# A change to a kernel

A Trainium2 kernel in raw Bass. Each change is traced through the code before it is run; then its result is given, and at the end why.

## The inputs

From the reference program:

~~~python
kernel_name = 'mk_gnn_resnorm_d2_gnn_r8_a955d6'
~~~

The reference program's inputs, by name, type and shape:

~~~text
x: float32 [1250, 768]
src: int32 [20000]
dst: int32 [20000]
L0_gnn_W1: float32 [768, 768]
L0_gnn_a_src1: float32 [8, 96]
L0_gnn_a_dst1: float32 [8, 96]
L0_gnn_b1: float32 [768]
L0_gnn_W2: float32 [768, 768]
L0_gnn_a_src2: float32 [1, 768]
L0_gnn_a_dst2: float32 [1, 768]
L0_gnn_b2: float32 [768]
L1_gnn_W1: float32 [768, 2048]
L1_gnn_a1_src: float32 [4, 512]
L1_gnn_a1_dst: float32 [4, 512]
L1_gnn_b1: float32 [2048]
L1_gnn_W2: float32 [2048, 768]
L1_gnn_a2_src: float32 [1, 768]
L1_gnn_a2_dst: float32 [1, 768]
L1_gnn_b2: float32 [768]
~~~

## The kernel

This version passes the check below. Parts that the changes do not touch are left out, as marked.

~~~python
from contextlib import ExitStack
import concourse.bass as bass
from concourse import mybir
from concourse.alu_op_type import AluOpType as ALU
ACT = mybir.ActivationFunctionType
AX = mybir.AxisListType
F32 = mybir.dt.float32
F16 = mybir.dt.float16
BF16 = mybir.dt.bfloat16
I32 = mybir.dt.int32
U16 = mybir.dt.uint16
BIG = 1e30
SLOPE = 0.2
W_SCALE = 64.0
def gnn_kernel(nc, x, src, dst, w1_0, as1_0, ad1_0, b1_0, w2_0, as2_0, ad2_0, b2_0,
               w1_1, as1_1, ad1_1, b1_1, w2_1, as2_1, ad2_1, b2_1, out):
    N, F = x.shape
    E = src.shape[0]
    P = 125
    T = N // P
    KF = F // 128
    HA, CA = as1_0.shape
    HB, CB = as1_1.shape
    KB = HB * CB // 128
    CC = CB // 128
    FH = F // 2
    PIECES = [(0, 500), (500, 375), (875, 375)]
    HALVES = [(0, FH + 1), (FH + 1, FH)]
    G0, G1, G2, GH = HA, HA + 1, HA + 1 + HB, HA + HB + 2
    FULL, REST = E // 128, E % 128
    assert N == T * P and FULL < 256 and F == 6 * 128
    as_rows = nc.dram_tensor("as_rows", (GH, N), F32, kind="Internal").ap()
    p_rows = nc.dram_tensor("p_rows", (GH, 2, N), F32, kind="Internal").ap()
    h1s_0 = nc.dram_tensor("h1s_0", (T, CA, HA, 2, P), F16, kind="Internal").ap()
    h1s_1 = nc.dram_tensor("h1s_1", (T, 128, KB, 2, P), F16, kind="Internal").ap()
    w2a_s = nc.dram_tensor("w2a_s", (CA, HA, 2, F), F16, kind="Internal").ap()
    w1b_s = nc.dram_tensor("w1b_s", (HB, 128, KF, 2, CB), F16, kind="Internal").ap()
    w2b_s = nc.dram_tensor("w2b_s", (128, KB, 2, F), F16, kind="Internal").ap()
    x1 = nc.dram_tensor("x1", (N, F), F32, kind="Internal").ap()
    x1t = nc.dram_tensor("x1t", (T, 128, 2 * KF * P), F16, kind="Internal").ap()
    with ExitStack() as ctx:
        def sb(name, shape, dt):
            return ctx.enter_context(nc.sbuf_tensor(name, shape, dt))
        def sem(name):
            return ctx.enter_context(nc.semaphore(name))
        PS = ctx.enter_context(nc.psum_tensor("PS", [128, 8, 512], F32))
        counts = sb("counts", [128, T, N], U16)
        nomask = sb("nomask", [128, T, N], BF16)
        hreg = sb("hreg", [128, T * 8 * 128], F32)
        areg = sb("areg", [128, T * N], F32)
        ring = sb("ring", [128, 4, N], F32)
        p_b = sb("p_b", [128, 2, N], F32)
        wbuf = sb("wbuf", [128, KF * 2 * CB], F16)
        stage = sb("stage", [128, 2, 512], F32)
        arow1 = sb("arow1", [128, 2, CB], F32)
        xt = sb("xt", [128, 2, 2, KF, P], F16)
        zb = sb("zb", [128, N], F32)
        hl_out = sb("hl_out", [128, 2, N], F16)
        ident = sb("ident", [128, 128], F32)
        no_ident = sb("no_ident", [128, P], BF16)
        al_src = sb("al_src", [128, GH, T], F32)
        al_dst = sb("al_dst", [128, GH, T], F32)
        mx = sb("mx", [128, T], F32)
        pcol = sb("pcol", [128, 2, T], F32)
        mcol = sb("mcol", [128, T], F32)
        al_low = sb("al_low", [128, 2, T], F32)
        al_rest = sb("al_rest", [128, 2, T], F32)
# ... lines 68 to 74 stand in the diff
        stats = sb("stats", [128, 2, 6], F32)
        aggr = sb("aggr", [128, 2], F32)
        rstd = sb("rstd", [128, 2], F32)
        zcol = sb("zcol", [128, 1], F32)
        h16 = hreg[:, :].bitcast(F16)
        GRP = 4
        STEPS_MAX = 256 // GRP
        a16 = areg[:, :].bitcast(F16)
        at = KF * 2 * F
        oh_src = a16[:, at:at + 2 * GRP * N].rearrange("p (r n) -> p r n", n=N)
        at += 2 * GRP * N
        oh_dst = a16[:, at:at + 2 * GRP * P].rearrange("p (r n) -> p r n", n=P)
        at += 2 * GRP * P
        node_iota = a16[:, at:at + N]
        zeros = a16[:, at + N:at + N + 500]
        ct = areg[:, T * N - N:T * N]
        assert (at + N + 500) // 2 <= T * N - N
# ... lines 92 to 108 left out
        ahl = a16[:, 0:2 * T * N].rearrange("p (l t n) -> p l t n", l=2, t=T)
# ... lines 110 to 117 left out
        as_0 = wf[:, 2 * F:2 * F + N]
# ... lines 119 to 123 left out
        h1t_a = [r16[0:CA, 4000 * s:4000 * s + HA * 2 * P].rearrange("p (k l n) -> p k l n", k=HA, l=2)
# ... lines 125 to 128 left out
        junk_lin = zb[:, :].bitcast(BF16)[:, 0:2 * F].rearrange("p (a n) -> p a n", a=2)
        junk_head = hl_out[:, 1, 0:2 * CB].bitcast(BF16).rearrange("p (a n) -> p a n", a=2)
        s_fill = sem("s_fill")
        s_const = sem("s_const")
# ... lines 133 to 164 left out
        alt_used = sem("alt_used")
        row_stored = sem("row_stored")
        asb_in = sem("asb_in")
        pb_in = sem("pb_in")
        m_done = sem("m_done")
        mt_done = sem("mt_done")
        mt_used = sem("mt_used")
        m_stored = sem("m_stored")
        sub_done = sem("sub_done")
        exp_done = sem("exp_done")
        mul_done = sem("mul_done")
        hi_done = sem("hi_done")
        lo_done = sem("lo_done")
# ... lines 178 to 183 stand in the diff
        chunk_done = sem("chunk_done")
        v_done = sem("v_done")
        e_done = sem("e_done")
        relu_free = sem("relu_free")
        u_done = sem("u_done")
        uh_done = sem("uh_done")
        ul_done = sem("ul_done")
        h1_stored = sem("h1_stored")
        h1t_in = [sem(f"h1t_in{i}") for i in range(2)]
        xt_in = [sem(f"xt_in{i}") for i in range(2)]
        o_done = sem("o_done")
# ... lines 195 to 206 left out
        D0, D1, D2, D3 = 0, T, 2 * T, 2 * T + HB * T
        HL = {G0: 0, **{G1 + k: 1 + k for k in range(HB)}, G2: HB + 1}
        NW0 = KF * 2
        JOBS = [(CA, FH, w2_0[k * CA:(k + 1) * CA, i * FH:(i + 1) * FH], w2a_s[:, k, :, i * FH:(i + 1) * FH])
                for k in range(HA) for i in range(2)]
        N_EARLY = len(JOBS)
        JOBS += [(128, CB, w1_1[j * 128:(j + 1) * 128, k * CB:(k + 1) * CB], w1b_s[k, :, j])
                 for k in range(HB) for j in range(KF)]
# ... lines 215 to 217 left out
        EARLY = [range(N_EARLY * t // T, N_EARLY * (t + 1) // T) for t in range(T)]
        LATE = [range(N_EARLY + (len(JOBS) - N_EARLY) * t // (2 * T), N_EARLY + (len(JOBS) - N_EARLY) * (t + 1) // (2 * T))
                for t in range(2 * T)]
        wsp = hl_out[:, :, 0:1024].rearrange("p s (l n) -> p s l n", l=2)
        def pieces():
            return enumerate(PIECES)
        @block.gpsimd
        def _(pool):
            nc.gpsimd.memset(edges, 5000).then_inc(s_fill, 1)
            nc.gpsimd.memset(ident[:], 0.0).then_inc(s_fill, 1)
# ... lines 228 to 234 stand in the diff
                           allow_small_or_imprecise_dtypes=True).then_inc(s_const, 1)
            nc.gpsimd.iota(pair_row[:, 0, :], [[1, STEPS_MAX], [0, GRP]], base=1, channel_multiplier=0,
                           allow_small_or_imprecise_dtypes=True).then_inc(s_const, 1)
            nc.gpsimd.iota(pair_row[:, 1, :], [[-1, STEPS_MAX], [0, GRP]], base=1000, channel_multiplier=0,
                           allow_small_or_imprecise_dtypes=True).then_inc(s_const, 1)
            nc.gpsimd.iota(tile_edge, [[P, 2]], base=0, channel_multiplier=P,
                           allow_small_or_imprecise_dtypes=True).then_inc(s_const, 1)
            pool.wait_ge(s_fill, 2)
            nc.gpsimd.affine_select(out=ident[:], in_=ident[:], compare_op=ALU.not_equal, fill=1.0,
                                    base=0, pattern=[[-1, 128]], channel_multiplier=1).then_inc(s_const, 1)
# ... lines 245 to 250 left out
            def split_io(jobs):
                for m in jobs:
                    rows, w, ap, _ = JOBS[m]
                    pool.wait_ge(w_lo, NW0 + m - 1)
                    pool.dma_start(stage[0:rows, m % 2, 0:w], ap).then_inc(w_in[m % 2], 16)
                    if m not in (0, N_EARLY):
                        store_split(m - 1)
                    if m in (N_EARLY - 1, len(JOBS) - 1):
                        store_split(m)
            def store_split(m):
                rows, w, _, to = JOBS[m]
                pool.wait_ge(w_lo, NW0 + m + 1)
                pool.dma_start(to, wsp[0:rows, m % 2, :, 0:w]).then_inc(ws_stored[m % 2], 16)
            def arows(n, view, a_s, a_d, used):
                if used:
# ... lines 266 to 278 stand in the diff
            weights(0, [(stage[:, (2 * k + i) % 2, 0:FH], w1_0[k * 128:(k + 1) * 128, i * FH:(i + 1) * FH])
                        for k in range(KF) for i in range(2)])
            for t in range(T):
                if t >= 2:
                    pool.wait_ge(xt_ready, t - 1)
                pool.dma_start(xin0[0:P, t % 2, :], x[t * P:(t + 1) * P, :]).then_inc(x_in[t % 2], 16)
                if t >= 2:
                    split_io(EARLY[t - 2])
# ... lines 287 to 293 stand in the diff
            pool.dma_start(w2a[0:CA], w2a_s).then_inc(w2_in, 16)
            pool.wait_ge(h1_stored, 32 * HA)
            for t in range(T):
                if t >= 2:
                    pool.wait_ge(lin_done, D1 + t - 1)
                else:
                    pool.wait_ge(ul_done, HA)
                pool.dma_start(h1t_a[t % 2], h1s_0[t]).then_inc(h1t_in[t % 2], 16)
                split_io(LATE[t])
            pool.wait_ge(arow_used, 2 * T)
# ... lines 304 to 313 left out
                    pool.wait_ge(x_in_used, T)
                pool.dma_start(arow1[:, 0, :], as1_1[k].partition_broadcast(128)).then_inc(arow_in, 16)
                pool.dma_start(arow1[:, 1, :], ad1_1[k].partition_broadcast(128)).then_inc(arow_in, 16)
                if k == 0:
                    for i in range(2):
                        pool.wait_ge(ws_stored[i], 8 * len(JOBS))
                else:
                    pool.wait_ge(lin_done, D2 + k * T)
                pool.dma_start(wbuf[:, :], w1b_s[k].rearrange("p k l n -> p (k l n)")).then_inc(w1b_in, 16)
            for i in range(2):
# ... lines 324 to 331 stand in the diff
                        pool.wait_ge(lin_done, D2 + n - 1)
# ... lines 333 to 340 stand in the diff
            for t in range(T):
                if t >= 2:
                    pool.wait_ge(lin_done, D3 + t - 1)
                else:
                    pool.wait_ge(ul_done, HA + KB)
                pool.dma_start(h1t_b[t % 2], h1s_1[t]).then_inc(h1t_in[t % 2], 16)
            pool.wait_ge(arow_used, (3 + HB) * T)
            pool.dma_start(b2_b, b2_1.partition_broadcast(128)).then_inc(b_in, 16)
            for i in range(2):
                pool.wait_ge(y_stored[i], 16 * (T // 2))
# ... lines 351 to 355 left out
        def _(sp):
# ... lines 357 to 363 left out
            def store_rows(g, n, nth):
                sp.wait_ge(alt_used, nth + 1)
# ... lines 366 to 368 left out
            def load_as(g):
# ... lines 370 to 373 left out
                elif g == G0:
                    sp.wait_ge(lin_done, D1 + T)
                sp.dma_start((as_0 if g < HA else as_b)[0:P], as_rows[g].partition_broadcast(P)).then_inc(asb_in, 16)
            def row_of_m(g):
                sp.wait_ge(mt_used, g + 1)
# ... lines 379 to 384 left out
            def store_h1(n, scratch, width, chunk):
                sp.wait_ge(uh_done, n + 1)
                sp.dma_start(scratch[:, :, chunk, 0, :].rearrange("t p n -> p t n"),
                             hl_out[0:width, 0, :].rearrange("p (t n) -> p t n", n=P)).then_inc(h1_stored, 16)
                sp.wait_ge(ul_done, n + 1)
                sp.dma_start(scratch[:, :, chunk, 1, :].rearrange("t p n -> p t n"),
                             hl_out[0:width, 1, :].rearrange("p (t n) -> p t n", n=P)).then_inc(h1_stored, 16)
# ... lines 392 to 395 left out
            for g in range(HA + 1):
# ... lines 397 to 400 left out
                if g >= 1:
                    store_h1(g - 1, h1s_0, CA, g - 1)
# ... lines 403 to 414 left out
            for k in range(HB):
                for c in range(CC):
                    n = HA + k * CC + c
                    if c == 2 and k + 1 < HB:
                        load_as(G1 + k + 1)
                        row_of_m(G1 + k + 1)
                    if c == 3 and k + 2 < HB:
                        store_rows(G1 + k + 2, 1, 4 + k)
                    store_h1(n, h1s_1, 128, k * CC + c)
            store_rows(G2, 1, 2 + HB)
            load_as(G2)
            row_of_m(G2)
            for d in range(T):
                sp.wait_ge(y_done, T + d + 1)
                sp.dma_start(out[d * P:(d + 1) * P, :], ytile[0:P, d % 2, :]).then_inc(y_stored[d % 2], 16)
            for i in range(2):
                sp.wait_ge(y_stored[i], 16 * T)
                sp.wait_ge(yt_stored[i], 16 * (T // 2))
# ... lines 433 to 439 stand in the diff
            for a in range(4):
                last = nc.tensor.transpose(PS[0:T, 1, a * 128:(a + 1) * 128], extent_rep[:, a, :], ident[:])
            last.then_inc(edge_turned, 1)
            def turn_counts(b):
                pe.wait_ge(ct_ready, 3 * (b + 1))
                for q in range(3):
                    n = 3 * b + q
                    if n >= 1:
                        pe.wait_ge(cb_free, n)
                    for st in range(4 * q, min(T, 4 * q + 4)):
                        last = nc.tensor.transpose(PS[0:P, 3, (st - 4 * q) * P:(st - 4 * q + 1) * P],
                                                   ct[0:P, st * P:(st + 1) * P], ident[0:P, 0:P])
                    last.then_inc(cb_ready, 1)
            def turn_x(n, tile, pe_wait):
# ... lines 454 to 457 left out
                for k in range(KF):
                    last = nc.tensor.transpose(PS[:, bank + k // 4, (k % 4) * P:(k % 4 + 1) * P],
                                               tile[:, k * 128:(k + 1) * 128], ident[0:P, 0:P])
                last.then_inc(xt_ready, 1)
            def dense(outs, lhs, rhs, chunks):
                for k in range(chunks):
                    for l in range(2):
                        for o, (c, w) in outs:
                            last = nc.tensor.matmul(o, lhs(k, l), rhs(k, 0, c, w), start=k == 0 and l == 0, stop=k == chunks - 1 and l == 1)
                        if l == 0:
                            for o, (c, w) in outs:
                                last = nc.tensor.matmul(o, lhs(k, 0), rhs(k, 1, c, w), start=False,
                                                        stop=False)
                return last
# ... lines 472 to 481 left out
            for b in range(T):
# ... lines 483 to 486 left out
                for q, (c, w) in pieces():
                    nc.tensor.matmul(PS[0:P, q, 0:w], zeros[:, 0:P], zeros[:, 0:w], start=True, stop=False)
                with pe.Fori(lo, hi, 1) as g:
# ... lines 490 to 492 left out
                    for k in range(GRP):
                        for q, (c, w) in pieces():
                            last = nc.tensor.matmul(PS[0:P, q, 0:w], oh_dst[:, slot * GRP + k, :],
                                                    oh_src[:, slot * GRP + k, c:c + w], start=False, stop=False)
                    last.then_inc(oh_free, 1)
                    pe.reg_add(done, done, 1)
                for q, (c, w) in pieces():
                    last = nc.tensor.matmul(PS[0:P, q, 0:w], zeros[:, 0:P], zeros[:, 0:w],
                                            start=False, stop=True)
                last.then_inc(cnt_done, 1)
# ... lines 503 to 506 left out
                if b >= 1:
                    pe.wait_ge(lin_used_a, b)
                dense([(PS[0:P, 6 + i, 0:FH], (i * FH, FH)) for i in range(2)],
                      lambda k, l: xt[:, b % 2, l, k, :], lambda k, l, c, w: w1a[:, k, l, c:c + w],
                      KF).then_inc(lin_done, 1)
                turn_counts(b)
            pe.wait_ge(lin_used_a, T)
            def turn_scores(g, n, nth):
                pe.wait_ge(al_done, nth + 1)
                nc.tensor.transpose(PS[0:n * T, 7, 0:P], al_src[0:P, g:g + n, :].rearrange("p h t -> p (h t)"),
                                    ident[0:P, 0:P]).then_inc(alt_done, 1)
# ... lines 518 to 548 stand in the diff
                    pe.wait_ge(h1t_in[t % 2], 16 * (t // 2 + 1) + (16 * (T // 2) if g == G2 else 0))
                    lin_free(d0 + t)
                    if t < 2:
                        pe.wait_ge(v_done, HA + (KB if g == G2 else 0))
                    b = 2 * (t % 2)
                    dense([(PS[0:P, b + i, 0:FH], (i * FH, FH)) for i in range(2)],
                          lambda k, l: h1t[t % 2][:, k, l, :], lambda k, l, c, w: w2[0:kp, k, l, c:c + w],
                          nk).then_inc(lin_done, 1)
                turn_scores(g, 1, nth)
                turn_m(g)
                pe.wait_ge(lin_used_a, d0 + T)
# ... lines 560 to 562 left out
                def tile(t, d, b, begin, end):
                    for la, lh in ((0, 0), (0, 1), (1, 0)):
                        for i, (c, w) in enumerate(HALVES):
                            last = nc.tensor.matmul(PS[0:P, b + i, 0:w], ahl[0:P, la, t, d * P:(d + 1) * P],
                                                    hl2[0:P, lh, t, c:c + w], start=begin and la + lh == 0,
                                                    stop=end and la == 1)
                    return last
                for t in range(T):
                    pe.wait_ge(lo_done, q0 + t + 1)
                    for d in range(3):
                        last = tile(t, d, 2 * d, t == 0, t == T - 1)
                        if t == T - 1:
                            last.then_inc(o_done, 1)
                for d in range(3, T):
                    pe.wait_ge(o_used, n0 + d - 2)
                    for t in range(T):
                        last = tile(t, d, 2 * (d % 3), t == 0, t == T - 1)
                        if d == T - 1 and t < T - 1:
                            last.then_inc(a_used, 1)
                    last.then_inc(o_done, 1)
# ... lines 583 to 587 left out
            def turn_y(d):
                if d == 0:
                    pe.wait_ge(mt_used, G0 + 1)
                turn_x(T + d, ytile[0:P, d % 2, :], lambda: pe.wait_ge(y_done, d + 1))
            second_layer(G0, 1, D1, CA, HA, h1t_a, w2a)
            def head_features(k):
                pe.wait_ge(w1b_in, 16 * (k + 1))
                if k >= 1:
                    pe.wait_ge(alt_used, 2 + k)
                    pe.wait_ge(mt_used, G1 + k)
                for t in range(T):
# ... lines 599 to 601 left out
                    dense([(PS[0:P, 6 + t % 2, 0:CB], (0, CB))],
# ... lines 603 to 607 left out
            def aggregate_1(k):
                for p in range(5 * k, 5 * k + CC + 1):
                    c1 = p - 5 * k - 1
                    bank = 3 * (p % 2)
                    if k >= 1 or c1 >= 1:
                        if (p - 2) % 5 == 0:
                            pe.wait_ge(zi_done, 3 * (HA + (p - 2) // 5 + 1))
                        else:
                            pe.wait_ge(v_done, HA + (p - 2) // 5 * CC + (p - 2) % 5)
                    for t in range(T):
                        if c1 < 0:
# ... lines 619 to 624 stand in the diff
                            for q, (c, w) in pieces():
                                last = nc.tensor.matmul(PS[:, bank + q, 0:w], lhs, ahl[0:P, l, t, c:c + w],
                                                        start=t == 0 and i == 0, stop=t == T - 1 and i == len(terms) - 1)
                        if c1 == CC - 1 and t < T - 1:
                            last.then_inc(a_used, 1)
                    last.then_inc(z_done if c1 < 0 else chunk_done, 1)
                    if c1 == 1 and k + 1 < HB:
                        turn_m(G1 + k + 1)
            head_features(0)
            turn_m(G1)
            head_features(1)
            for k in range(HB):
                aggregate_1(k)
                if k + 2 < HB:
                    head_features(k + 2)
            second_layer(G2, 2 + HB, D3, 128, KB, h1t_b, w2b)
        def a_free(eng, g, t):
            if g == 0:
                eng.wait_ge(lin_done, T)
            elif g == G0:
                eng.wait_ge(lin_done, D1 + T)
            elif g == G2:
                eng.wait_ge(lin_done, D3 + T)
            elif g <= HA:
                eng.wait_ge(a_used, T * (g - 1) + t + 1)
            else:
                before = T * HA + (T - 1) * HL[g - 1]
                if t < T - 1:
                    eng.wait_ge(a_used, before + t + 1)
                elif g == G1:
                    eng.wait_ge(o_done, T)
                else:
                    eng.wait_ge(chunk_done, CC * (g - G1))
        def out_free(eng, n):
            if n >= 1:
                eng.wait_ge(h1_stored, 32 * n)
            if n in (0, HA):
                for i in range(2):
# ... lines 663 to 669 stand in the diff
                    m = min(T, 4 * q + 4) - 4 * q
                    nc.scalar.activation(counts[0:P, 4 * q:4 * q + m, b * P:(b + 1) * P],
                                         PS[0:P, 3, 0:m * P].rearrange("p (a e) -> p a e", e=P),
                                         ACT.Copy).then_inc(cb_free, 1)
            def split_weights(first, his, stages):
                for i, (hi, st) in enumerate(zip(his, stages)):
                    n = first + i
                    act.wait_ge(w_in[n % 2], 16 * (n // 2 + 1))
                    nc.scalar.activation(hi, st, ACT.Copy, scale=W_SCALE).then_inc(w_hi, 1)
            def split_jobs(jobs):
                for m in jobs:
                    rows, w, _, _ = JOBS[m]
# ... lines 682 to 687 left out
                    nc.scalar.activation(wsp[0:rows, m % 2, 0, 0:w], stage[0:rows, m % 2, 0:w], ACT.Copy,
# ... lines 689 to 691 left out
            def x_high(n):
# ... lines 693 to 696 left out
                elif n >= T + 2:
                    act.wait_ge(yt_stored[n % 2], 16 * ((n - T) // 2))
                bank = 4 if n < T else 6
                nc.scalar.activation(xt[:, n % 2, 0, 0:4, :], PS[:, bank, 0:4 * P].rearrange("p (a e) -> p a e", e=P), ACT.Copy)
                nc.scalar.activation(xt[:, n % 2, 0, 4:6, :], PS[:, bank + 1, 0:2 * P].rearrange("p (a e) -> p a e", e=P),
                                     ACT.Copy).then_inc(xt_hi, 1)
            def scores_out(n, nth):
# ... lines 704 to 706 left out
                nc.scalar.activation(row_out[0:n * T, 0, :], PS[0:n * T, 7, 0:P], ACT.Copy).then_inc(alt_used, 1)
            def m_out(g):
# ... lines 709 to 711 left out
                nc.scalar.activation(row_out[0:2 * T, 1, :], PS[0:2 * T, 7, P:2 * P], ACT.Copy).then_inc(mt_used, 1)
            def weights_of(g, evac=None):
# ... lines 714 to 720 left out
                def high(t):
                    if halves:
                        j = j0 + t
                        act.wait_ge(mul_done, j + 1)
                        a_free(act, g, t)
                        nc.scalar.activation(ahl[0:P, 0, t, :], ring[0:P, 2 + j % 2, :], ACT.Copy).then_inc(hi_done, 1)
                for t in range(T + 1):
                    if t < T:
                        exp(t)
                    if t >= 1:
                        high(t - 1)
                    if t < T and evac:
                        evac(t)
            def sums_out(rows, bank):
# ... lines 735 to 740 stand in the diff
                                     bias=b1[0:width, g:g + 1]).then_inc(relu_free, 1)
                act.wait_ge(relu_free, n + 1)
                nc.scalar.activation(ring[0:width, at, :], ring[0:width, at, :], ACT.Relu,
                                     bias=b1[0:width, g:g + 1]).then_inc(e_done, 1)
            def elu_high(n, width, at):
                act.wait_ge(u_done, n + 1)
                out_free(act, n)
                nc.scalar.activation(hl_out[0:width, 0, :], ring[0:width, at, :], ACT.Identity,
                                     bias=eps_c[0:width, 3:4]).then_inc(uh_done, 1)
            split_weights(0, [w1a[:, k, 0, i * FH:(i + 1) * FH] for k in range(KF) for i in range(2)],
                          [stage[:, i % 2, 0:FH] for i in range(NW0)])
            x_high(0)
            for b in range(T):
# ... lines 754 to 756 left out
                for q, (c, w) in pieces():
                    nc.scalar.activation(ct[0:P, c:c + w], PS[0:P, q, 0:w], ACT.Copy).then_inc(ct_ready, 1)
                for q, (c, w) in pieces():
                    nc.scalar.activation(nomask[0:P, b, c:c + w], PS[0:P, q, 0:w], ACT.Relu,
                                         bias=bigc[0:P], scale=-BIG).then_inc(cnt_free, 1)
                if b + 1 < T:
                    x_high(b + 1)
                act.wait_ge(lin_done, b + 1)
                for i in range(2):
                    last = nc.scalar.activation(h0[0:P, b, 4 * i:4 * i + 4, 0:CA],
                                                PS[0:P, 6 + i, 0:FH].rearrange("p (h c) -> p h c", c=CA),
                                                ACT.Copy, scale=1.0 / W_SCALE)
                last.then_inc(lin_used_a, 1)
                count_blocks(b)
                split_early(b)
# ... lines 772 to 791 stand in the diff
                else:
                    for t in range(T):
                        activate(t)
            def second_layer(g, nth, d0):
                for t in range(T):
                    act.wait_ge(lin_done, d0 + t + 1)
                    b = 2 * (t % 2)
                    nc.scalar.activation(hl2[0:P, 0, t, 0:F].rearrange("p (a n) -> p a n", a=2),
                                         PS[0:P, b:b + 2, 0:FH], ACT.Copy, scale=1.0 / W_SCALE).then_inc(lin_used_a, 1)
                    if g == G0:
# ... lines 802 to 806 left out
                for d in range(T):
                    act.wait_ge(var_done, n0 + d + 1)
                    nc.scalar.activation(rstd[0:P, 0:1], aggr[0:P, 1:2], ACT.Sqrt, bias=eps_c[0:P, 0:1]).then_inc(std_done, 1)
# ... lines 810 to 813 left out
            def head_high(k, t):
                n = D2 + k * T + t
                act.wait_ge(lin_done, n + 1)
                nc.scalar.activation(hh[0:P, k % 2, 0, t, :], PS[0:P, 6 + t % 2, 0:CB], ACT.Copy,
                                     scale=1.0 / W_SCALE).then_inc(lin_used_a, 1)
            for t in range(T):
                head_high(0, t)
            scores_out(1, 2)
            m_out(G1)
            for t in range(T):
                head_high(1, t)
            scores_out(1, 3)
# ... lines 826 to 832 stand in the diff
                        m_out(G1 + k + 1)
                    if c == 3 and k + 1 < HB:
                        if k + 2 < HB:
                            weights_of(G1 + k + 1, lambda t: head_high(k + 2, t))
                            scores_out(1, 4 + k)
                        else:
                            weights_of(G1 + k + 1)
                    elu_exp(n, 128, HA + k * CC + c, 0)
                    elu_high(n, 128, 0)
                    act.wait_ge(ul_done, n + 1)
            second_layer(G2, 2 + HB, D3)
        @block.vector
        def _(dve):
# ... lines 846 to 851 left out
                return (sums[0] - 1) % 2
            def link(ins):
                steps[0] += 1
                ins.then_inc(dve_step, 1)
                dve.wait_ge(dve_step, steps[0])
            dve.wait_ge(s_edges, 96)
            link(nc.vector.tensor_copy(edges_f, edges.rearrange("p a b e -> p (a b) e")))
            nc.vector.tensor_reduce(extent[:, 0:2], edges_f[:, 2:4, :], AX.X, ALU.min)
            link(nc.vector.tensor_reduce(extent[:, 2:4], edges_f[:, 2:4, :], AX.X, ALU.max))
            nc.vector.tensor_copy(extent_rep, extent.unsqueeze(2).to_broadcast([128, 4, T])).then_inc(extent_done, 1)
# ... lines 862 to 868 stand in the diff
            link(nc.vector.scalar_tensor_tensor(out=touch, in0=most, scalar=tile_edge[:, 0:1], in1=touch,
                                                op0=ALU.is_ge, op1=ALU.mult))
            for i in range(2):
                link(nc.vector.tensor_tensor_reduce(out=touch_junk, in0=touch, in1=pair_row[:, i, :], scale=1.0,
                                                    scalar=0.0, op0=ALU.mult, op1=ALU.max,
                                                    accum_out=span_f[:, i:i + 1]))
            link(nc.vector.tensor_scalar(span_f[:, 2:3], span_f[:, 1:2], -1.0, 1000.0, ALU.mult, ALU.add))
            link(nc.vector.tensor_scalar(span_f[:, 2:3], span_f[:, 2:3], STEPS_MAX - 1.0, None, ALU.min))
            link(nc.vector.scalar_tensor_tensor(out=span_f[:, 3:4], in0=span_f[:, 2:3], scalar=1.0,
                                                in1=span_f[:, 0:1], op0=ALU.add, op1=ALU.max))
# ... lines 879 to 882 left out
            def one_hots(b):
                lo = dve.value_load(span[b:b + 1, 0:1], min_val=0, max_val=STEPS_MAX - 1)
                hi = dve.value_load(span[b:b + 1, 1:2], min_val=1, max_val=STEPS_MAX)
                with dve.Fori(lo, hi, 1) as g:
# ... lines 887 to 889 left out
                    for k in range(GRP):
                        nc.vector.tensor_scalar(oh_src[:, slot * GRP + k, :], node_iota,
                                                edge_cols[:, bass.ds(g * GRP + k, 1)], None, ALU.is_equal)
                        last = nc.vector.tensor_scalar(oh_dst[:, slot * GRP + k, :], node_iota[:, b * P:(b + 1) * P],
                                                       edge_cols[:, bass.ds(g * GRP + k + 256, 1)], None,
                                                       ALU.is_equal)
                    last.then_inc(oh_ready, 1)
# ... lines 897 to 902 left out
            def split_jobs(jobs):
                for m in jobs:
                    rows, w, _, _ = JOBS[m]
# ... lines 906 to 908 left out
                    nc.vector.scalar_tensor_tensor(out=wsp[0:rows, m % 2, 1, 0:w], in0=stage[0:rows, m % 2, 0:w],
                                                   scalar=W_SCALE, in1=wsp[0:rows, m % 2, 0, 0:w], op0=ALU.mult,
# ... lines 911 to 913 left out
            def x_low(n):
                dve.wait_ge(xt_hi, n + 1)
                bank = 4 if n < T else 6
                nc.vector.tensor_tensor(xt[:, n % 2, 1, 0:4, :], PS[:, bank, 0:4 * P].rearrange("p (a e) -> p a e", e=P),
                                        xt[:, n % 2, 0, 0:4, :], ALU.subtract)
                nc.vector.tensor_tensor(xt[:, n % 2, 1, 4:6, :], PS[:, bank + 1, 0:2 * P].rearrange("p (a e) -> p a e", e=P),
                                        xt[:, n % 2, 0, 4:6, :], ALU.subtract).then_inc(xt_lo, 1)
            nc.vector.memset(h0[:, :, :, CA:128], 1.0).then_inc(ones_done, 1)
# ... lines 922 to 925 left out
            def scores_0(t):
                dve.wait_ge(lin_used_a, t + 1)
                for i in range(2):
                    link(nc.vector.tensor_tensor(prod[0:P, i, :].rearrange("p (h c) -> p h c", c=CA),
                                                 h0[0:P, t, :, 0:CA],
                                                 arow[0:P, i, :].rearrange("p (h c) -> p h c", c=CA), ALU.mult))
                for i, al in enumerate((al_src, al_dst)):
                    link(nc.vector.tensor_reduce(al[0:P, 0:HA, t],
                                                 prod[0:P, i, :].rearrange("p (h c) -> p h c", c=CA), AX.X, ALU.add))
# ... lines 935 to 965 left out
            def weights_of(g, evac=None):
# ... lines 967 to 991 left out
                        j = j0 + t
                        dve.wait_ge(hi_done, HL[g] * T + t + 1)
                        nc.vector.tensor_tensor(ahl[0:P, 1, t, :], ring[0:P, 2 + j % 2, :], ahl[0:P, 0, t, :],
                                                ALU.subtract).then_inc(lo_done, 1)
                for t in range(T + 2):
                    if t < T:
                        sub(t)
                    if 1 <= t <= T:
                        mul(t - 1)
                    if t >= 2:
# ... lines 1002 to 1007 stand in the diff
                for q, (c, w) in pieces():
                    last = nc.vector.tensor_tensor(ring[0:width, at, c:c + w], PS[0:width, bank + q, 0:w],
                                                   zb[0:width, c:c + w], ALU.mult)
                last.then_inc(v_done, 1)
            def elu_sum(n, width, at):
                dve.wait_ge(e_done, n + 1)
                nc.vector.scalar_tensor_tensor(out=ring[0:width, at, :], in0=ring[0:width, at + 1, :], scalar=1.0,
                                               in1=ring[0:width, at, :], op0=ALU.min, op1=ALU.add).then_inc(u_done, 1)
            def elu_low(n, width, at):
                dve.wait_ge(uh_done, n + 1)
                out_free(dve, n)
                nc.vector.scalar_tensor_tensor(out=hl_out[0:width, 1, :], in0=ring[0:width, at, :], scalar=1.0,
                                               in1=hl_out[0:width, 0, :], op0=ALU.subtract,
                                               op1=ALU.subtract).then_inc(ul_done, 1)
            maxima(0)
            for g in range(HA + 1):
# ... lines 1024 to 1035 stand in the diff
                    weights_of(g, activate if g >= 1 else None)
                else:
                    for t in range(T):
                        activate(t)
            def second_layer(g, nth, d0):
                if g == G2:
                    dve.wait_ge(chunk_done, CC * HB)
                nc.vector.memset(hl2[:, 0, :, F:F + 1], 1.0)
                nc.vector.memset(hl2[:, 1, :, F:F + 1], 0.0)
                dve.wait_ge(arow_in, 64 if g == G0 else 64 + 32 * HB + 32)
                for t in range(T):
                    b = 2 * (t % 2)
                    acc = PS[0:P, b:b + 2, 0:FH]
# ... lines 1049 to 1067 left out
                for d in range(T):
# ... lines 1069 to 1078 left out
                    link(nc.vector.tensor_scalar(zcol[0:P], PS[0:P, b + 1, F - FH - 1:F - FH], 1e-16, None, ALU.add))
                    link(nc.vector.reciprocal(zcol[0:P], zcol[0:P]))
# ... lines 1081 to 1084 left out
                    nc.vector.scalar_tensor_tensor(out=y[:, 0:FH + 1], in0=PS[0:P, b, 0:FH + 1], scalar=zcol[0:P],
                                                   in1=xs[:, 0:FH + 1], op0=ALU.mult, op1=ALU.add)
                    nc.vector.scalar_tensor_tensor(out=y[:, FH + 1:F], in0=PS[0:P, b + 1, 0:FH - 1], scalar=zcol[0:P],
# ... lines 1088 to 1090 left out
                    for i in range(2):
                        last = nc.vector.bn_stats(stats[0:P, i, :], y[:, i * FH:(i + 1) * FH])
                    link(last)
                    nc.vector.bn_aggr(aggr[0:P], stats[0:P].rearrange("p a s -> p (a s)")).then_inc(var_done, 1)
                    dve.wait_ge(std_done, n + 1)
                    link(nc.vector.reciprocal(rstd[0:P, 1:2], rstd[0:P, 0:1]))
# ... lines 1097 to 1105 left out
            link(nc.vector.tensor_scalar(no_ident[0:P], ident[0:P, 0:P], -1.0, 1.0, ALU.mult, ALU.add))
            for pairs, op, by in ((counts, ALU.add, ident), (nomask, ALU.mult, no_ident)):
                flat = pairs[0:P].rearrange("p t n -> p (t n)")
                own = flat[:, 0:(T - 1) * (N + P)].rearrange("p (t n) -> p t n", n=N + P)[:, :, 0:P]
                nc.vector.tensor_tensor(own, own, by[0:P, 0:P].unsqueeze(1).to_broadcast([P, T - 1, P]), op)
                own = flat[:, T * N - P:]
                link(nc.vector.tensor_tensor(own, own, by[0:P, 0:P], op))
            def head_low(k, t):
                n = D2 + k * T + t
                acc = PS[0:P, 6 + t % 2, 0:CB]
# ... lines 1116 to 1122 left out
                                                          scale=1.0 / W_SCALE, scalar=0.0, op0=ALU.mult, op1=ALU.add,
                                                          accum_out=al[0:P, G1 + k, t:t + 1]).then_inc(sum_done, 1)
                dve.wait_ge(sum_done, sums[0])
                nc.vector.nop().then_inc(lin_used_v, 1)
                nc.vector.nop().then_inc(arow_used, 1)
                if t == T - 1:
                    nc.vector.nop().then_inc(al_done, 1)
            for t in range(T):
                head_low(0, t)
            maxima(G1)
            for t in range(T):
# ... lines 1134 to 1140 stand in the diff
                        maxima(G1 + k + 1)
                    if c == 3 and k + 1 < HB:
                        if k + 2 < HB:
                            dve.wait_ge(h1_stored, 32 * n)
                            weights_of(G1 + k + 1, lambda t: head_low(k + 2, t))
                        else:
                            weights_of(G1 + k + 1)
                    dve.wait_ge(chunk_done, k * CC + c + 1)
                    elu_scale(n, 128, 3 * ((5 * k + 1 + c) % 2), 0)
                    elu_sum(n, 128, 0)
                    elu_low(n, 128, 0)
                    dve.wait_ge(ul_done, n + 1)
            second_layer(G2, 2 + HB, D3)
# ... lines 1154 to 1169 left out
~~~

## The check

Each version is built for the chip and then run in the instruction-level simulator with its race detector on. The run must end, and the outputs must be finite and agree with the reference within bounds. A version can fail by a data race, a semaphore race, a deadlock, NaN or inf, wrong values, a read of memory that it has not written, or a refusal by the build. The simulator fills memory that was never written with NaN and refuses most reads of bytes that still belong to an earlier tile. The race detector takes semaphore waits and drains, with what follows from them, as order. Queue order serves between TensorE's matmuls and transposes, except in the row-tile case below; on another engine it does not order a compute instruction's write after an earlier compute instruction's read, whatever the distance. It also counts as data races, when nothing orders them, two engines on one PSUM bank and 32-partition quadrant, reads included; two matmuls from different row tiles of one tiling mode into one bank and quadrant; and two Pool instructions in which different Q7 cores both read or both write the same 16 partitions, the cores being counted from each operand's start partition. A wait on an engine's compute instruction covers its earlier compute instructions. Most reads of SBUF or PSUM bytes last written under another tensor's name are refused, padding included.

## Change 1, to the kernel above

~~~diff
--- before.py
+++ after.py
@@ -68,7 +68,7 @@
         mtmp = sb("mtmp", [128, T], F32)
         row_out = sb("row_out", [80, 2, P], F32)
         b1 = sb("b1", [128, HA + KB], F32)
-        share = sb("share", [128, CA], F32)
+        rz = sb("rz", [128, T], F32)
         ones = sb("ones", [128, 128], F16)
         bigc = sb("bigc", [128, 1], F32)
         eps_c = sb("eps_c", [128, 4], F32)
@@ -178,6 +178,7 @@
         a_used = sem("a_used")
         z_done = sem("z_done")
         zi_done = sem("zi_done")
+        zt_done = sem("zt_done")
         zr_done = sem("zr_done")
         zp_done = sem("zp_done")
         zb_done = sem("zb_done")
@@ -228,7 +229,6 @@
             nc.gpsimd.memset(zeros, 0.0).then_inc(oh_free, 2)
             nc.gpsimd.memset(bigc[:], BIG).then_inc(s_const, 1)
             nc.gpsimd.memset(ones[:], 1.0).then_inc(s_const, 1)
-            nc.gpsimd.memset(share[:], 1.0 / 32).then_inc(s_const, 1)
             for i, value in enumerate((1e-5, 1e-16, 1.0, -1.0)):
                 nc.gpsimd.memset(eps_c[:, i:i + 1], value).then_inc(s_const, 1)
             nc.gpsimd.iota(node_iota, [[1, N]], base=0, channel_multiplier=0,
@@ -266,13 +266,6 @@
                     pool.wait_ge(arow_used, used)
                 pool.dma_start(view[:, 0, :], a_s.partition_broadcast(128)).then_inc(arow_in, 16)
                 pool.dma_start(view[:, 1, :], a_d.partition_broadcast(128)).then_inc(arow_in, 16)
-            def reciprocals(block_):
-                for g in range(HA) if block_ == 0 else ():
-                    divide(g, slice(CA, 128))
-            def divide(n, rows):
-                pool.wait_ge(zi_done, 3 * (n + 1))
-                nc.gpsimd.tensor_tensor(zb[rows, :], zb[rows, :], eps_c[rows, 3:4].to_broadcast([rows.stop - rows.start, N]),
-                                        ALU.pow).then_inc(zr_done, 1)
             pool.dma_start(b1[0:CA, 0:HA], b1_0.rearrange("(h c) -> c h", c=CA), allow_slow_non_contiguous=True).then_inc(b_in, 16)
             pool.dma_start(b1[:, HA:HA + KB], b1_1.rearrange("(h c) -> c h", c=128), allow_slow_non_contiguous=True).then_inc(b_in, 16)
             arows(0, arow, as1_0.rearrange("h c -> (h c)"), ad1_0.rearrange("h c -> (h c)"), 0)
@@ -287,7 +280,6 @@
             split_io(EARLY[T - 2])
             split_io(EARLY[T - 1])
             arows(1, arow, as2_0.rearrange("h c -> (h c)"), ad2_0.rearrange("h c -> (h c)"), T)
-            reciprocals(0)
             for i in range(2):
                 pool.wait_ge(ws_stored[i], 8 * N_EARLY)
             pool.wait_ge(a_used, T * HA)
@@ -324,8 +316,6 @@
                 pool.wait_ge(yt_stored[i], 16 * (T // 2))
             for k in range(HB):
                 head_inputs(k)
-                if k >= 2:
-                    divide(HA + k - 2, slice(0, 128))
                 for t in range(T):
                     n = k * T + t
                     if n >= 2:
@@ -333,8 +323,6 @@
                     pool.dma_start(xt[:, t % 2].rearrange("p l k n -> p (l k n)"), x1t[t]).then_inc(xt_in[t % 2], 16)
             pool.wait_ge(lin_done, D2 + HB * T)
             arows(2, arow, as2_1.rearrange("h c -> (h c)"), ad2_1.rearrange("h c -> (h c)"), (2 + HB) * T)
-            for k in range(HB - 2, HB):
-                divide(HA + k, slice(0, 128))
             pool.wait_ge(chunk_done, CC * HB)
             pool.dma_start(w2b, w2b_s).then_inc(w2_in, 16)
             pool.wait_ge(h1_stored, 32 * (HA + KB))
@@ -433,7 +421,7 @@
             sp.wait_ge(h1_stored, 32 * (HA + KB))
         @block.tensor
         def _(pe):
-            pe.wait_ge(s_const, 12)
+            pe.wait_ge(s_const, 11)
             pe.wait_ge(extent_done, 1)
             for a in range(4):
                 nc.tensor.transpose(PS[:, 0, a * 128:(a + 1) * 128], edges_f[:, a, :], ident[:])
@@ -518,31 +506,52 @@
             def turn_m(g):
                 pe.wait_ge(m_done, g + 1)
                 nc.tensor.transpose(PS[0:2 * T, 7, P:2 * P], pcol[0:P].rearrange("p a t -> p (a t)"), ident[0:P, 0:P]).then_inc(mt_done, 1)
+            def z_step(n, t):
+                if t == 2:
+                    turn_z(n, CA if n < HA else 0)
+                if 4 <= t < 7:
+                    spread_z(n, t - 4)
             def aggregate_0(g):
                 bank = 3 * (g % 2)
                 if g >= 2:
                     pe.wait_ge(v_done, g - 1)
                 for t in range(T):
+                    if g >= 1:
+                        z_step(g - 1, t)
                     pe.wait_ge(mul_done, g * T + t + 1)
                     for q, (c, w) in pieces():
                         last = nc.tensor.matmul(PS[:, bank + q, 0:w], h0[0:P, t, g, :], a32[0:P, t, c:c + w],
                                                 start=t == 0, stop=t == T - 1)
                     last.then_inc(a_used, 1)
-            def spread_z(g):
-                pe.wait_ge(zr_done, g + 1)
-                for q, (c, w) in pieces():
-                    n = 3 * g + q
-                    if n >= 1:
-                        pe.wait_ge(zb_done, n)
-                    nc.tensor.matmul(PS[0:CA, 6, 0:w], share[CA:128, :], zb[CA:128, c:c + w],
-                                     start=True, stop=True).then_inc(zp_done, 1)
+            def turn_z(n, row):
+                pe.wait_ge(zi_done, 3 * (n + 1))
+                if n < HA:
+                    pe.wait_ge(mt_used, min(n + 3, HA))
+                elif n < HA + HB:
+                    pe.wait_ge(alt_used, min(4 + n - HA, 2 + HB))
+                    pe.wait_ge(mt_used, n + 2)
+                for t in range(T):
+                    last = nc.tensor.transpose(PS[0:P, 7, 2 * P + t:2 * P + t + 1], zb[row:row + 1, t * P:(t + 1) * P],
+                                               ident[row:row + 1, row:row + 1])
+                last.then_inc(zt_done, 1)
+            def spread_z(n, q):
+                if q == 0:
+                    pe.wait_ge(zr_done, n + 1)
+                if 3 * n + q >= 1:
+                    pe.wait_ge(zb_done, 3 * n + q)
+                c, w = PIECES[q]
+                for t in range(c // P, (c + w) // P):
+                    last = nc.tensor.matmul(PS[:, 6, t * P - c:(t + 1) * P - c], rz[0:P, t:t + 1].to_broadcast([P, 128]),
+                                            ident[0:P, 0:P], start=True, stop=True)
+                last.then_inc(zp_done, 1)
             turn_scores(0, HA, 0)
             turn_m(0)
             for g in range(HA):
                 if g + 1 < HA:
                     turn_m(g + 1)
                 aggregate_0(g)
-                spread_z(g)
+            for t in range(T):
+                z_step(HA - 1, t)
             def second_layer(g, nth, d0, kp, nk, h1t, w2):
                 pe.wait_ge(w2_in, 16 if g == G0 else 32)
                 for t in range(T):
@@ -619,6 +628,8 @@
                             pe.wait_ge(lo_done, (HL[G1 + k]) * T + t + 1)
                             terms = [(ones[0:P, :], 0), (ones[0:P, :], 1)]
                         else:
+                            if c1 == 0:
+                                z_step(HA + k, t)
                             hs = [hh[0:P, k % 2, l, t, c1 * 128:(c1 + 1) * 128] for l in range(2)]
                             terms = [(hs[0], 0), (hs[0], 1), (hs[1], 0)]
                         for i, (lhs, l) in enumerate(terms):
@@ -663,7 +674,7 @@
                     eng.wait_ge(ws_stored[i], 8 * (len(JOBS) if n else N_EARLY))
         @block.scalar
         def _(act):
-            act.wait_ge(s_const, 12)
+            act.wait_ge(s_const, 11)
             def count_blocks(b):
                 for q in range(3):
                     act.wait_ge(cb_ready, 3 * b + q + 1)
@@ -735,6 +746,10 @@
                 for q, (c, w) in pieces():
                     nc.scalar.activation(zb[rows, c:c + w], PS[rows, bank + q, 0:w], ACT.Identity,
                                          bias=eps_c[rows, 1:2]).then_inc(zi_done, 1)
+            def z_out(n, width):
+                for q, (c, w) in pieces():
+                    act.wait_ge(zp_done, 3 * n + q + 1)
+                    nc.scalar.activation(zb[0:width, c:c + w], PS[0:width, 6, 0:w], ACT.Copy).then_inc(zb_done, 1)
             def elu_exp(n, width, g, at):
                 act.wait_ge(v_done, n + 1)
                 nc.scalar.activation(ring[0:width, at + 1, :], ring[0:width, at, :], ACT.Exp,
@@ -772,20 +787,17 @@
             scores_out(HA, 0)
             m_out(0)
             for g in range(HA + 1):
-                if g >= 1:
-                    act.wait_ge(a_used, T * g)
-                    if g >= 2:
-                        act.wait_ge(v_done, g - 1)
-                    sums_out(slice(CA, 128), 3 * ((g - 1) % 2))
-                    for q, (c, w) in pieces():
-                        act.wait_ge(zp_done, 3 * (g - 1) + q + 1)
-                        nc.scalar.activation(zb[0:CA, c:c + w], PS[0:CA, 6, 0:w], ACT.Copy).then_inc(zb_done, 1)
                 if g + 1 < HA:
                     m_out(g + 1)
                 def activate(t):
-                    if t == 3:
+                    if t == 1:
+                        act.wait_ge(a_used, T * g)
+                        sums_out(slice(CA, CA + 1), 3 * ((g - 1) % 2))
+                    if t == 4:
+                        z_out(g - 1, CA)
+                    if t == 6:
                         elu_exp(g - 1, CA, g - 1, 2)
-                    if t == 7:
+                    if t == 8:
                         elu_high(g - 1, CA, 2)
                 if g < HA:
                     weights_of(g, activate if g >= 1 else None)
@@ -826,7 +838,8 @@
             weights_of(G1)
             for k in range(HB):
                 act.wait_ge(z_done, k + 1)
-                sums_out(slice(0, 128), 3 * (5 * k % 2))
+                sums_out(slice(0, 1), 3 * (5 * k % 2))
+                z_out(HA + k, 128)
                 for c in range(CC):
                     n = HA + k * CC + c
                     if c == 2 and k + 1 < HB:
@@ -862,7 +875,7 @@
             dve.wait_ge(edge_turned, 1)
             nc.vector.tensor_copy(edge_cols, PS[:, 0, :])
             link(nc.vector.tensor_copy(extent_rows, PS[0:T, 1, :].rearrange("p (a e) -> p a e", e=128)))
-            dve.wait_ge(s_const, 12)
+            dve.wait_ge(s_const, 11)
             least = extent_rows[:, 0:2, :].rearrange("p a e -> p (a e)")
             most = extent_rows[:, 2:4, :].rearrange("p a e -> p (a e)")
             link(nc.vector.tensor_scalar(touch, least, tile_edge[:, 1:2], None, ALU.is_lt))
@@ -1002,6 +1015,9 @@
                         low(t - 2)
                     if t < T and evac:
                         evac(t)
+            def invert_z(n):
+                dve.wait_ge(zt_done, n + 1)
+                nc.vector.reciprocal(rz[0:P], PS[0:P, 7, 2 * P:2 * P + T]).then_inc(zr_done, 1)
             def elu_scale(n, width, bank, at):
                 if n >= 1:
                     dve.wait_ge(ul_done, n)
@@ -1024,12 +1040,14 @@
                 if g + 1 < HA:
                     maxima(g + 1)
                 def activate(t):
-                    if t == 1:
+                    if t == 3:
+                        invert_z(g - 1)
+                    if t == 5:
                         dve.wait_ge(zb_done, 3 * g)
                         elu_scale(g - 1, CA, 3 * ((g - 1) % 2), 2)
-                    if t == 5:
+                    if t == 7:
                         elu_sum(g - 1, CA, 2)
-                    if t == 8:
+                    if t == 9:
                         elu_low(g - 1, CA, 2)
                         dve.wait_ge(ul_done, g)
                 if g < HA:
@@ -1134,7 +1152,8 @@
                 head_low(1, t)
             weights_of(G1)
             for k in range(HB):
-                dve.wait_ge(zr_done, HA + k + 1)
+                invert_z(HA + k)
+                dve.wait_ge(zb_done, 3 * (HA + k + 1))
                 for c in range(CC):
                     n = HA + k * CC + c
                     if c == 2 and k + 1 < HB:
~~~

### Trace

1. Hunks in order.
 - `share` goes; `rz` [128,10] F32 comes; semaphore `zt_done` is new.
 - The memset of `share` goes, and the three `s_const` waits drop from 12 to 11.
 - Pool loses `reciprocals` and `divide`, hence its `zi_done` waits, its in-place pow on `zb` and its `zr_done` increments.
 - PE gains `z_step`, `turn_z` (bank 7, columns 250 to 259) and a new `spread_z` (bank 6). They run inside `aggregate_0`, after its loop, and in `aggregate_1` at `c1 == 0`.
 - ACT: `sums_out` shrinks to one row (CA or 0), `z_out` is new, and the `activate` slots become 1, 4, 6, 8.
 - DVE: `invert_z` is new, the `activate` slots become 3, 5, 7, 9, and head blocks wait on `zb_done`.

2. Sizes. `row_out` has 80 rows and receives `HA * T` rows. F = 768, P = 125, and PIECES cover N = 1250, so T = 10, HA = 8, CA = 96. `spread_z` covers tiles 0-3, 4-6 and 7-9 for q = 0, 1, 2, at columns 0-499, 0-374 and 0-374 of bank 6. All fit in 512.

3. Does 11 match `s_const`? `bigc` 1, `ones` 1, four `eps_c` memsets, `node_iota` 1, `pair_row` 2, `tile_edge` 1, `affine_select` 1: total 11. The count agrees.

4. Are the new operands legal and written first? `turn_z` takes `zb[96:97, ...]` with `ident[96:97, 96:97]`, both on partition 96, and gives [125,1] in fp32. The rows come from `sums_out(slice(CA, CA + 1), ...)`, which increments `zi_done` three times; PE waits `3 * (n + 1)`. `rz[0:P]` is fully written by `invert_z` before `zr_done`. Broadcasting one `rz` column against the identity gives out[m, j] = rz[j], so the values are the intended reciprocals.

5. Can bank 7 collide? `turn_z(0)` runs at t = 2 of `aggregate_0(1)`, after `turn_m(2)` was issued. It waits `mt_used >= 3`, so ACT's `m_out(2)` has finished reading. The next write, `turn_m(3)`, needs `m_done >= 4`, which follows `maxima(3)` on DVE, after `invert_z(0)`. The Trainium skill's rule to guard PSUM by bank × quadrant is met here by those waits.

6. Bank 6: each piece after the first waits on `zb_done` for the one before, and `pe.wait_ge(lin_used_a, T)` clears layer-0 readers. `z_out` writes `zb[0:96]` while `turn_z` reads row 96, so those bytes are disjoint. DVE's earlier `elu_scale` read of `zb` is covered by ACT's `v_done` wait in `elu_exp`.

7. Do the new slots in the three loops let one another advance? Take g = 1, n = 0.
 - PE, per t: first `z_step(g - 1, t)`, then `pe.wait_ge(mul_done, g * T + t + 1)`, then the matmuls.
 - DVE, per t: `sub(t)`, `mul(t - 1)`, then `evac(t)`.
 - ACT, per t: `exp(t)`, then `evac(t)`.
 The body of `mul` is left out. Its calls and the consumers' counts (`mul_done, j + 1` in `high`, `g * T + t + 1` on PE) make `mul(t)` the producer of the count for tile t.

8. First trips. DVE does sub 0; sub 1, mul 0; sub 2, mul 1. `mul_done` reaches 12. PE issues t = 0 and t = 1. ACT at t = 1 waits `a_used >= 10`, met by `aggregate_0(0)`, and brings `zi_done` to 3. PE at t = 2 runs `turn_z(0)` and sets `zt_done` to 1. DVE at t = 3 does sub 3, mul 2, then `invert_z(0)`: the wait passes and `zr_done` becomes 1. Nothing sticks so far.

9. Middle trips. DVE at t = 4 does sub 4 and mul 3, and `mul_done` is 14. PE passes t = 3, then at t = 4 runs `spread_z(0, 0)`, so `zp_done` is 1, and waits `mul_done >= 15`. ACT at t = 4 enters `z_out(0, CA)`: piece 0 gives `zb_done` 1, then it waits `zp_done >= 2`. DVE at t = 5 does sub 5 and mul 4, making `mul_done` 15, then `activate(5)` executes `dve.wait_ge(zb_done, 3 * g)`, that is `zb_done >= 3`.
 `sub(5)` needs no ACT trip beyond t = 4 on the printed lines. Were its hidden ring waits to hold DVE earlier, that would only stop it sooner.

10. PE finishes t = 4. At t = 5 it runs `spread_z(0, 1)`, with `zb_done >= 1` met, and `zp_done` is 2. ACT copies piece 1, `zb_done` is 2, and ACT waits `zp_done >= 3`. PE now reaches its own t = 5 wait: `mul_done >= 1 * 10 + 5 + 1 = 16`. The count is 15. The sixteenth increment is `mul(5)`, which DVE calls only in trip t = 6, after `activate(5)` returns.

11. Is there another source for piece 2? `if 4 <= t < 7: spread_z(n, t - 4)` issues q = 2 only at t = 6, behind PE's t = 5 wait. `zb_done` is incremented only in `z_out`, which needs `zp_done >= 3`. The cycle is therefore closed: DVE waits for `zb_done` 3, ACT for `zp_done` 3, PE for `mul_done` 16, and that needs DVE. All three queues issue in program order, so no schedule escapes. The removed order ran all three pieces of `spread_z(g)` after `aggregate_0(g)`, outside the next head's `mul_done` waits.

12. Remaining places. The tail `for t in range(T): z_step(HA - 1, t)` has no `mul_done` wait, and in G0's branch DVE runs `activate` alone, so that head would not close the cycle. In `aggregate_1` the z steps at `c1 == 0` wait on `lo_done` counts already reached by `c1 = -1`, and DVE's `zb_done` wait comes after `weights_of`. These close, though the run does not reach them.

13. Weighing. The waits in steps 5 and 6 order the new accesses, and no build refusal follows from the printed lines. The cycle at g = 1, between DVE trip 5 and PE trip 5, is met on every schedule. The forecast is a deadlock in the first overlapped head.

Verdict before the run: it deadlocks (chance of passing: 4 in 100).

### Result

The version deadlocked.

~~~text
DeadlockException: Deadlock detected!
simulate(): machine quiescent with 51 timeline(s) still parked — deadlock:
  core 0 I-12838: parked on SemWait { wait: SyncWait { sync_type: semaphore, id: 156, ant_name: Some("zb_done"), wait_mode: sem_ge_imm, wait_value: Some(3), wait_reg: None }, receive_overhead_ns: 7 }
  core 0 I-183: parked on SemWait { wait: SyncWait { sync_type: semaphore, id: 150, ant_name: Some("a_used"), wait_mode: sem_ge_imm, wait_value: Some(80), wait_reg: None }, receive_overhead_ns: 8 }
  core 0 I-3304: parked on SemWait { wait: SyncWait { sync_type: semaphore, id: 147, ant_name: Some("mul_done"), wait_mode: sem_ge_imm, wait_value: Some(16), wait_reg: None }, receive_overhead_ns: 29 }
[cut]
~~~

## Trying a fix

Step 11's cycle: `zb_done` 3 is DVE's wait, `mul_done` 16 PE's; Pool's `a_used` 80 merely follows. The message is cut before any ACT `zp_done` line. All pieces must precede PE's t = 5 wait; delaying DVE alone would leave ACT's `z_out` blocking `exp(5)`.

~~~diff
--- before.py
+++ after.py
@@ -510,6 +510,7 @@
                 if t == 2:
                     turn_z(n, CA if n < HA else 0)
-                if 4 <= t < 7:
-                    spread_z(n, t - 4)
+                if t == 4:
+                    for q in range(3):
+                        spread_z(n, q)
             def aggregate_0(g):
                 bank = 3 * (g % 2)
~~~

PE reaches t = 4 once `mul(3)` is done, which DVE issues before `activate(5)`. It then alternates with ACT's `z_out` through all three pieces, so `zb_done` reaches 3 without `mul(5)`. The counts and bank 6 order are unchanged, and `aggregate_1` and the tail use the same helper safely. The remaining risk is a fault beyond head 1, such as a race in later bank 7 use, but the printed waits appear to order it. Chance of passing: 84 in 100.

The patched version passed the check.

The run confirms that head 1's cycle is gone and the rest passes in the simulator; the patched version was not run on a chip. It cures the fault, giving up the one-piece-per-trip spread: PE now waits for ACT's copies within t = 4. "All pieces must precede PE's t = 5 wait" holds only for the kept slots: `z_out` at 5 with DVE's wait at 6 would also open this cycle (not run).

## Why change 1 failed

The rule comes from the code: each queue takes its waits in program order, so an engine must not wait for work that another issues only behind an increment that the waiter itself gives after that wait, be it directly or through a third engine, as here. Before change 1, all of `spread_z(g)` followed `aggregate_0(g)`, outside the next head's `mul_done` waits. A chip would hang too: the Trainium skill's page on debugging hangs names unsatisfiable semaphore waits as a cause.

The trace in hindsight. The forecast was right, and by the real cause. Steps 9 to 11 decided it: 15 against 16 on `mul_done`, with piece 2 only at t = 6. The message prints the wait values; the count 15 comes from the trace.

Step 12 is false in one phrase: "the z steps at `c1 == 0` wait on `lo_done` counts already reached". The printed `lo_done` wait stands in the `c1 < 0` branch; `z_step` waits on `zi_done`, `alt_used`, `mt_used`, `zr_done` and `zb_done`. Its conclusion that those places close is borne out by the patched version, which ran through them and passed.

Step 7 inferred the body of `mul` from its consumers, and step 9 allowed for hidden ring waits in `sub`; the reported wait for 16 and the passing run agree with the inference. The `a_used` value 80 agrees with T × HA = 10 × 8.

To carry over. When work for the previous head is slotted into another head's pipelined loop on several engines, list each engine's waits by trip and check that no engine waits for a piece that another issues only behind an increment the waiter gives after that wait, directly or through a third engine.
